# A change to a kernel

A Trainium2 kernel in Tile. Each change is traced through the code before it is run; then its result is given, and at the end why.

## The kernel

This version passes the check below. Parts that the changes do not touch are left out, as marked.

~~~python
import math
from contextlib import ExitStack
import numpy as np
import concourse.bass as bass
import concourse.tile as tile
from concourse import mybir
from concourse.masks import make_identity
from concourse._compat import with_exitstack
F32 = mybir.dt.float32
I32 = mybir.dt.int32
AF = mybir.ActivationFunctionType
ALU = mybir.AluOpType
AX = mybir.AxisListType
PSUM = bass.MemoryType.PSUM
P = 128
D = 256
H = 16
HD = 16
PW = 32
NE = 64
# ... lines 21 to 28 left out
XPW = D + NE + 1
@with_exitstack
def tile_decoder_layer(
    ctx: ExitStack,
    tc: tile.TileContext,
    x: bass.AP,
    xT: bass.AP,
# ... lines 36 to 54 left out
):
    nc = tc.nc
    B, T, _ = x.shape
    S = condT.shape[2]
    NI = T // P
    NT = B * T
    assert T == 2 * P and S <= P
    const = ctx.enter_context(tc.tile_pool(name="const", bufs=1))
    dram = ctx.enter_context(tc.tile_pool(name="dram", bufs=1, space=bass.MemoryType.DRAM))
    slots = dram.tile([NE * CAP, XPW], F32, name="slots")
# ... lines 65 to 69 left out
    def weights(src, name, now=False):
        k, m = src.shape
# ... lines 72 to 75 left out
        else:
            late.append((t, view))
        return t
    def row(src, name):
        n = src.shape[0]
# ... lines 81 to 85 left out
    cosr = const.tile([P, NI, HD], F32, name="cosr")
    sinr = const.tile([P, NI, HD], F32, name="sinr")
# ... lines 88 to 91 left out
    w_xin = weights(xin_wT, "w_xin")
    b_xqk = row(xin_b[: 2 * D], "b_xqk")
    w_xout = weights(xout_wT, "w_xout")
# ... lines 95 to 116 left out
    ones = const.tile([P, P], F32, name="ones")
    nc.gpsimd.memset(ones, 1.0)
# ... lines 119 to 129 left out
    zero = const.tile([P, XPW], F32, name="zero")
# ... lines 131 to 133 left out
    lam_v = const.tile([P, 4, HD // 2], F32, name="lam_v")
    for n, v in enumerate(lams):
        nc.scalar.dma_start(out=lam_v[:, n, :], in_=v.unsqueeze(0).to_broadcast([P, HD // 2]))
    coef = const.tile([P, 2, H], F32, name="coef")
    class InOrder:
        def __init__(self, engine):
            self.engine, self.last, self.loose = engine, [], False
        def __getattr__(self, name):
            f = getattr(self.engine, name)
            def call(*args, **kwargs):
                ins = f(*args, **kwargs)
                for before in self.last[:1] if self.loose else self.last:
                    tc.add_manual_dep(
                        ins.ins,
                        before.name,
                        mybir.DependencyInfo(
                            mybir.DependencyClass.NoSync, mybir.DependencyReason.DATA
                        ),
                        reason="program order",
                    )
                self.last = self.last + [ins.ins] if self.loose else [ins.ins]
                return ins
            return call
# ... lines 157 to 163 stand in the diff
        return trp.tile([P, 512], F32, tag="tr", name="tr")
    TB = min(512, NT)
    NQ = TB // P
    NBLK = NT // TB
# ... lines 168 to 174 stand in the diff
            )
            return t
        def gelu(hp, gT):
            act.activation(
                gT.rearrange("p f (q t) -> p f t q", q=NQ),
                hp[:, :, :TB].rearrange("p f (t q) -> p f t q", q=NQ),
                AF.Gelu_apprx_tanh,
            )
        def keep(k, q2, ps):
            if q2 == 0:
                ys[k] = ypool().tile([P, NQ, D], F32, tag="y", name="y")
            act.copy(ys[k][:, 2 * q2 : 2 * q2 + 2, :], ps)
            if 2 * q2 + 2 == NQ:
                whole.add(k)
        before = None
        loaded = {k: load(k) for k in range(2)}
        gTs = {}
        for k in range(NBLK + 1):
            for f2 in range(2):
                if k == NBLK:
                    continue
                if f2 == 0 and k + 2 < NBLK:
                    loaded[k + 2] = load(k + 2)
                if before:
                    before()
                hp = scp.tile([P, 2, 512], F32, tag="sc", name="h")
                for f in range(2):
                    f0 = (2 * f2 + f) * P
                    for c in range(D // P):
                        pe.matmul(
                            hp[:, f, :TB],
                            lhsT=w_s1[:, c, f0 : f0 + P],
                            rhs=loaded[k][:, c, :],
# ... lines 208 to 214 stand in the diff
                if k == 0:
                    continue
                if before:
                    before()
                ps = bank().rearrange("p (q d) -> p q d", q=2)
                for q in range(2):
                    for f in range(SF // P):
                        pe.matmul(
                            ps[:, q, :],
                            lhsT=gTs[k - 1, f // 2][
                                :, f % 2, (2 * q2 + q) * P : (2 * q2 + q + 1) * P
                            ],
                            rhs=w_s2[:, f, :],
                            start=(f == 0),
                            stop=(f == SF // P - 1),
                        )
                before = lambda k=k, q2=q2, ps=ps: keep(k - 1, q2, ps)
                yield
# ... lines 233 to 248 stand in the diff
                out.append(t)
            return out
        c0 = slice(HD, HD + 1)
# ... lines 252 to 261 stand in the diff
            [P, 2, H, PW],
            "pad_xk",
            1,
            [
                lambda t, g=g, s=s: t[:, s, 4 * g : 4 * g + 4, HD + 2 * g + s]
                for g in range(4)
# ... lines 268 to 274 stand in the diff
            nc.vector.memset(t, LOW)
            all_vals.append(t)
        plan = {}
        def load_late():
            for t, view in late:
                sp.dma_start(out=t, in_=view)
        def fold():
            lam_p = small.tile([P, 2, HD // 2], F32, tag="lam_p", name="lam_p", bufs=1)
            lam_q = lam_v.rearrange("p (a b) d -> p a b d", b=2)
            dve.tensor_mul(lam_p, lam_q[:, :, 0, :], lam_q[:, :, 1, :])
            lam_s = small.tile([P, 2], F32, tag="lam_s", name="lam_s", bufs=1)
            dve.tensor_reduce(lam_s, lam_p, AX.X, ALU.add)
            lam_e = small.tile([P, 2], F32, tag="lam_e", name="lam_e", bufs=1)
            act.activation(lam_e, lam_s, AF.Exp)
            lam = small.tile([P, 1], F32, tag="lam", name="lam", bufs=1)
            dve.tensor_sub(lam, lam_e[:, 0:1], lam_e[:, 1:2])
            dve.tensor_scalar(lam, lam, LAMBDA_INIT, 1.0 - LAMBDA_INIT, ALU.add, ALU.mult)
            dve.memset(coef[:, 0, :], 1.0 - LAMBDA_INIT)
            dve.tensor_copy(coef[:, 1, :], lam.to_broadcast([P, H]))
            dve.tensor_sub(lam, coef[:, 0, 0:1], coef[:, 1, 0:1])
            for n, (w, b) in enumerate(((w_out, b_out), (w_xout, b_xout))):
                ps = bank()[:, :D]
                for c in range(D // P):
                    pe.matmul(
                        ps,
                        lhsT=bv[:, n, c : c + 1].to_broadcast([P, P]),
                        rhs=w[:, c, :],
                        start=(c == 0),
                        stop=(c == D // P - 1),
                    )
                if n == 0:
                    dve.tensor_add(b, ps, b)
                else:
                    dve.scalar_tensor_tensor(b, ps, lam, b, ALU.mult, ALU.add)
        def clear(n):
            rows = slots[n * 6 * P : (n + 1) * 6 * P, :]
            sp.dma_start(
# ... lines 312 to 318 stand in the diff
        def both(v):
            return v.unsqueeze(1).to_broadcast([P, NI, v.shape[1]])
        class Batch:
            taken = None
            def __init__(self, b):
                self.b = b
                self.qk, self.v, self.xq, self.xk, self.xv, self.vals = (
                    p[b % len(p)] for p in (pad_qk, pad_v, pad_xq, pad_xk, pad_xv, all_vals)
# ... lines 327 to 352 stand in the diff
                    (9, "pre", self.add_max, "qT"),
                    (14, "av", self.values, 0),
                    (14, "av", self.values, 1),
                    (15, "pre", self.values_moved, 0),
                    (18, "av", self.values, 2),
                    (18, "av", self.values, 3),
                    (19, "pre", self.values_moved, 1),
                    (20, "mm", self.back, 0),
                    (20, "mm", self.back, 1),
                    (21, "pre", self.weigh, 0),
                    (21, "pre", self.weigh, 1),
                    (24, "mm", self.transpose, "aT", lambda: self.at),
                    (25, "pre", self.moved, "aT"),
                    (25, "mm", self.project, "aT", "o", w_out),
# ... lines 367 to 423 stand in the diff
                return out
            def transpose(self, key, src):
                src = src()
                ps = self.ps[key] = bank().rearrange("p (c t) -> p c t", c=D // P)
                for i in range(NI):
                    for c in range(D // P):
                        pe.transpose(
                            ps[:, c, i * P : (i + 1) * P], src[:, i, c * P : (c + 1) * P], ident
                        )
            def moved(self, key):
                t = self.t[key] = late_wk.tile([P, D // P, T], F32, tag="T2", name="T2")
                act.copy(t, self.ps.pop(key))
            def heads(self, key, gg, pad):
                ps = self.ps[key, gg] = bank().rearrange("p (g t) -> p g t", g=2)
                for g in range(2):
                    for i in range(NI):
                        h0 = 4 * (2 * gg + g)
                        pe.transpose(
                            ps[:, g, i * P : (i + 1) * P],
                            pad(i)[:, h0 : h0 + 4, :].rearrange("p h w -> p (h w)"),
                            ident,
# ... lines 445 to 452 stand in the diff
                ps = self.ps["max"] = bank()[:, :T]
                for i in range(NI):
                    pe.transpose(
                        ps[:, i * P : (i + 1) * P],
                        pad_mx[n][:, i].rearrange("p h w -> p (h w)"),
                        ident,
                    )
            def add_max(self, key):
                t = wk.tile([P, T], F32, tag="mT", name="mT")
                act.copy(t, self.ps.pop("max"))
                for gg in range(2):
                    q = self.t[key, gg]
                    pool.tensor_add(q, q, t.unsqueeze(1).to_broadcast([P, 2, T]))
            def project(self, key, to, w):
                srcT = self.t.pop(key)
                ps = self.ps[to] = bank().rearrange("p (i m) -> p i m", i=NI)
                for i in range(NI):
                    for c in range(D // P):
                        pe.matmul(
                            ps[:, i, :],
# ... lines 473 to 477 left out
            def stats(self, n):
                r = self.x1 if n == 1 else self.xpt
                st = small.tile([P, NI, 6], F32, tag="st", name="st")
                self.mv = small.tile([P, NI, 2], F32, tag="mv", name="mv")
                for i in range(NI):
                    dve.bn_stats(st[:, i, :], r[:, i, :D])
                    dve.bn_aggr(self.mv[:, i, :], st[:, i, :])
                rs = small.tile([P, NI], F32, tag="rs", name="rs")
                pool.tensor_scalar(rs, self.mv[:, :, 1], LN_EPS, None, ALU.add)
                self.rstd = small.tile([P, NI], F32, tag="rstd", name="rstd")
                pool.tensor_tensor(self.rstd, rs, mhalf[:, :NI], ALU.pow)
            def normalise(self, n):
                r = self.x1 if n == 1 else self.xpt
                for i in range(NI):
                    dve.tensor_scalar(
                        r[:, i, :D],
                        r[:, i, :D],
                        self.mv[:, i, 0:1],
                        self.rstd[:, i : i + 1],
                        ALU.subtract,
# ... lines 498 to 506 stand in the diff
                for c in range(D // P):
                    pe.matmul(
                        ps,
                        lhsT=self.t["xT"][:, c, i * P : (i + 1) * P],
                        rhs=w_qkv[:, c, : 2 * D],
                        start=(c == 0),
                        stop=(c == D // P - 1),
                    )
# ... lines 515 to 525 stand in the diff
                s2 = qkb.rearrange("p a (d two) -> p a two d", two=2)
                pf = self.qk[:, i].rearrange("p a h w -> p (a h) w")
                pool.tensor_sub(pf[:, :, : HD // 2], c2[:, :, 0, :], s2[:, :, 1, :])
                pool.tensor_add(pf[:, :, HD // 2 : HD], c2[:, :, 1, :], s2[:, :, 0, :])
            def bias_x(self):
                pool.tensor_add(self.xt, self.xt, both(b_out))
            def put_v(self):
                act.copy(
                    self.v[:, :, :, :HD].rearrange("p i h d -> p (i h) d"),
                    self.ps.pop("v").rearrange("p i (h d) -> p (i h) d", h=H),
                )
            def cond_load(self):
                t = self.t["c"] = wk.tile([P, D // P, S], F32, tag="cT", name="cT")
                sp.dma_start(
                    out=t, in_=condT[self.b].rearrange("(c p) s -> p c s", p=P)
                )
            def cond_project(self):
                kv = self.ps["kv"] = bank()
                for c in range(D // P):
                    pe.matmul(
                        kv[:S, :],
                        lhsT=self.t["c"][:, c, :],
                        rhs=w_xin[:, c, D:],
                        start=(c == 0),
                        stop=(c == D // P - 1),
                    )
            def put_kv(self):
                kvh = self.ps.pop("kv")[:S, :].rearrange("p (a h d) -> p a h d", a=2, h=H)
                bk = b_xqk[:S, D:].rearrange("p (h d) -> p h d", h=H)
                for s in range(2):
                    cols = slice(s * hs, (s + 1) * hs)
                    dve.tensor_add(self.xk[:S, s, :, cols], kvh[:, 0, :, cols], bk[:, :, cols])
                act.copy(self.xv[:S, :, :HD], kvh[:, 1])
            def keys_transpose(self, gg):
                ps = self.ps["k2", gg] = bank().rearrange("p (g t) -> p g t", g=4)
                for g2 in range(2):
                    for s in range(2):
                        h0 = 4 * (2 * gg + g2)
                        pe.transpose(
                            ps[:, 2 * g2 + s, :S],
                            self.xk[:S, s, h0 : h0 + 4, :].rearrange("p h w -> p (h w)"),
# ... lines 567 to 576 stand in the diff
                cross = k >= self.m2
                g, j0 = divmod(2 * (k - (self.m2 if cross else self.m1)), 4)
                sc = scp.tile([P, 2, 512], F32, tag="sc", name="sc")
                qT = self.t["yT" if cross else "qT", g // 2]
                mms = []
                for i in range(NI):
# ... lines 583 to 589 stand in the diff
                        mms.append(
                            (
                                sc[:, j, i * n : (i + 1) * n],
                                qT[rows, g % 2, i * P : (i + 1) * P],
                                rhs,
                            )
                        )
                def read():
                    if cross:
                        at = slice(HD + 2 * g, HD + 2 * g + 2)
                        dve.tensor_reduce(
                            pad_mx[1][:, :, j0 : j0 + 2, at].rearrange("p i h s -> p h i s"),
                            sc[:, :, : NI * 2 * S].rearrange(
                                "p h (i s k) -> p h i s k", i=NI, s=2
                            ),
                            AX.X,
                            ALU.max,
                            negate=True,
                        )
                    else:
                        dve.tensor_reduce(
                            pad_mx[0][:, :, j0 : j0 + 2, HD + g].rearrange("p i h -> p h i"),
                            sc.rearrange("p h (i k) -> p h i k", i=NI),
                            AX.X,
                            ALU.max,
                            negate=True,
                        )
                return mms, read
            def weights(self, k):
                cross = k >= self.e2
                g, j0 = divmod(2 * (k - (self.e2 if cross else self.e1)), 4)
                j0 = 2 - j0
                sc = scp.tile([P, 2, 512], F32, tag="sc", name="sc")
                qT = self.t["yT" if cross else "qT", g // 2]
                n = S if cross else P
                mms = []
                for kc in range(2):
# ... lines 627 to 633 stand in the diff
                def read():
                    pt = wk.tile([P, 2, 512], F32, tag="pt", name="pt", bufs=6)
                    scale = 1.0 / math.sqrt(hs) if cross else HD**-0.5
                    act.activation(pt[:n], sc[:n], AF.Exp, scale=scale)
                    self.t["pt", g, j0] = pt
                return mms, read
            def values(self, g):
                gg, g2 = divmod(g, 2)
                if g2 == 0:
                    self.ps["av"] = trp.tile([P, 2, T], F32, tag="tr", name="av")
                pts = [self.t.pop(("pt", g, j0)) for j0 in (0, 2)]
                for kc in range(NI):
                    for j in range(4):
                        pe.matmul(
                            self.ps["av"][PW * j : PW * (j + 1), g2, :],
                            lhsT=self.v[:, kc, 4 * g + j, :],
                            rhs=pts[j // 2][:, j % 2, kc * T : (kc + 1) * T],
                            start=(kc == 0),
                            stop=(kc == NI - 1),
                        )
            def values_moved(self, gg):
                ot = self.t["ot", gg] = wk.tile([P, 2, T], F32, tag="ot", name="ot", bufs=4)
                act.copy(ot, self.ps.pop("av"))
            def back(self, i):
                ps = self.ps["b", i] = bank()
                for g in range(4):
                    pe.transpose(
                        ps[:, g * P : (g + 1) * P],
                        self.t["ot", g // 2][:, g % 2, i * P : (i + 1) * P],
                        ident,
                    )
            def weigh(self, i):
                if i == 0:
                    self.at = late_wk.tile([P, NI, D], F32, tag="at", name="at")
                pw = self.ps.pop(("b", i)).rearrange("p (h w) -> p h w", h=H)
                rd = small.tile([P, H], F32, tag="rd", name="rd")
                dve.reciprocal(rd, pw[:, :, HD])
                dve.tensor_mul(
                    self.at[:, i, :].rearrange("p (h d) -> p h d", h=H),
                    pw[:, :, :HD],
# ... lines 674 to 680 stand in the diff
                for i in range(NI):
                    dve.tensor_add(
                        self.xq[:, i, :, :HD],
                        ps[:, i, :].rearrange("p (h d) -> p h d", h=H),
                        b_xqk[:, :D].rearrange("p (h d) -> p h d", h=H),
                    )
            def bias_x1(self):
                pool.tensor_add(self.x1, self.x1, both(b_xout))
            def xvalues(self, g):
                av = self.ps["av", g] = trp.tile([P, 2, T], F32, tag="tr", name="av")
                pts = [self.t.pop(("pt", g, j0)) for j0 in (0, 2)]
                for s in range(2):
                    for j in range(4):
                        pe.matmul(
                            av[PW * j : PW * (j + 1), s, :],
                            lhsT=self.xv[:S, 4 * g + j, :],
                            rhs=pts[j // 2][:S, j % 2, s * T : (s + 1) * T],
                            start=True,
                            stop=True,
                        )
            def xvalues_moved(self, g):
                ot = self.t["ot", g] = wk.tile([P, 2, T], F32, tag="ot", name="ot", bufs=4)
                act.copy(ot, self.ps.pop(("av", g)))
            def xback(self, i):
                for s in range(2):
                    ps = self.ps["xb", s] = bank()
                    for g in range(4):
                        pe.transpose(
                            ps[:, g * P : (g + 1) * P],
                            self.t["ot", g][:, s, i * P : (i + 1) * P],
                            ident,
                        )
            def xweigh(self, i):
                if i == 0:
                    self.at = late_wk.tile([P, NI, D], F32, tag="at", name="at")
                rd = small.tile([P, 2, H], F32, tag="rd2", name="rd2")
                parts = late_wk.tile([P, 2, D], F32, tag="parts", name="parts", bufs=1)
                for s in range(2):
                    pw = self.ps.pop(("xb", s)).rearrange("p (h w) -> p h w", h=H)
                    dve.reciprocal(rd[:, s, :], pw[:, :, HD])
                    dve.tensor_mul(rd[:, s, :], rd[:, s, :], coef[:, s, :])
                    dve.tensor_mul(
                        parts[:, s, :].rearrange("p (h d) -> p h d", h=H),
                        pw[:, :, :HD],
                        rd[:, s, :].unsqueeze(2).to_broadcast([P, H, HD]),
# ... lines 726 to 732 stand in the diff
            def router(self):
                lg = self.ps["lg"] = bank()[:, : NI * NE].rearrange("p (i e) -> p i e", i=NI)
                srcT = self.t.pop("x2T")
                for i in range(NI):
                    for c in range(D // P):
                        pe.matmul(
                            lg[:, i, :],
                            lhsT=srcT[:, c, i * P : (i + 1) * P],
                            rhs=w_router[:, c, :],
                            start=(c == 0),
                            stop=(c == D // P - 1),
                        )
            def sigmoid(self):
                act.activation(self.ps["lg"], self.ps["lg"], AF.Exp, scale=-1.0)
            def route(self, n):
                if n == 0:
                    self.sg = small.tile([P, NI, NE], F32, tag="sg", name="sg")
                sg, vl = self.sg, self.vals
                if n == 0:
                    dve.tensor_scalar(sg, self.ps.pop("lg"), 1.0, None, ALU.add)
# ... lines 753 to 783 left out
                else:
# ... lines 785 to 788 left out
                    dve.tensor_mul(
                        self.xpt[:, :, D : D + NE], sg, tot.unsqueeze(2).to_broadcast([P, NI, NE])
                    )
            def places(self):
                ps = self.ps["k"] = bank()[:, : NI * NE]
                for k, (w, src) in enumerate(((before_it, self.sel), (ones, self.count))):
# ... lines 795 to 801 left out
            def keys(self):
                ps = self.ps.pop("k").rearrange("p (i e) -> p i e", i=NI)
                self.has = small.tile([P, NI, NE], F32, tag="has", name="has", bufs=1)
# ... lines 805 to 807 left out
                self.key = small.tile([P, NI, NE], F32, tag="key", name="key", bufs=1)
                dve.tensor_sub(
                    self.key, place.unsqueeze(1).to_broadcast([P, NI, NE]), ps
                )
            def slots_of(self):
                dve.tensor_mul(self.key, self.key, self.has)
                top = small.tile([P, NI, 8], F32, tag="top", name="top")
                for i in range(NI):
                    dve.max(top[:, i, :], self.key[:, i, :])
                self.slot = small.tile([P, NI, 8], I32, tag="slot", name="slot")
# ... lines 818 to 820 left out
            def dispatch(self, i, j):
                pool.loose = True
                ins = pool.indirect_dma_start(
                    out=slots[:, :],
                    out_offset=bass.IndirectOffsetOnAxis(ap=self.slot[:, i, j : j + 1], axis=0),
                    in_=self.xpt[:, i, :],
# ... lines 827 to 829 left out
                )
                pool.loose = False
                tc.declare_no_dep(ins.ins, group="dispatch", reason="distinct rows")
                tc.add_to_no_dep_group("dispatch", ins.ins)
            def store(self):
                cols = slice(self.b * T, (self.b + 1) * T)
                sp.dma_start(
                    out=x2T_d[:, cols].rearrange("(c p) t -> p c t", p=P), in_=self.t["x2T"]
                )
                sp.dma_start(
                    out=acc[0][cols, :].rearrange("(i p) d -> p i d", p=P),
                    in_=self.xpt[:, :, :D],
                )
                sp.dma_start(
                    out=acc[1][cols, :].rearrange("(i p) d -> p i d", p=P),
                    in_=zero[:, :D].unsqueeze(1).to_broadcast([P, NI, D]),
                )
        batches = [Batch(b) for b in range(B)]
        ypools = []
        pieces = shared(lambda: ypools[0])
        def run(tick, part):
# ... lines 851 to 860 stand in the diff
                    pairs.append(bt.weights(k))
            for n in range(2):
                for mms, _ in pairs:
                    for dst, lhsT, rhs in mms[2 * n : 2 * n + 2]:
                        pe.matmul(dst, lhsT=lhsT, rhs=rhs, start=True, stop=True)
            for _, read in pairs:
# ... lines 867 to 873 stand in the diff
    with ExitStack() as two:
        four = two.enter_context(tc.tile_pool(name="four", bufs=10))
        wk = two.enter_context(tc.tile_pool(name="wk2", bufs=2))
        small = two.enter_context(tc.tile_pool(name="small2", bufs=3))
        ypool = two.enter_context(tc.tile_pool(name="ypool", bufs=NBLK))
        ypools.append(ypool)
        EG = 4
        START = 7
        def rows_of(eg):
            xs = wk.tile([CAP, EG, XPW], F32, tag="xs", name="xs", bufs=4)
            sp.dma_start(
                out=xs,
                in_=slots[eg * EG * CAP : (eg + 1) * EG * CAP, :].rearrange(
                    "(e s) d -> s e d", s=CAP
                ),
            )
            return xs
        def tokens_of(eg):
            code = xs_of[eg][:, :, D + NE]
            empty = small.tile([CAP, EG], F32, tag="empty", name="empty")
# ... lines 894 to 896 left out
            idx = small.tile([CAP, EG], I32, name=f"idx{eg}", bufs=1)
# ... lines 898 to 906 left out
        class Pair:
            def __init__(self, n):
                self.es = (2 * n, 2 * n + 1)
            def turn(self):
# ... lines 911 to 918 left out
            def turned(self):
                self.xsT = wk.tile([P, 2, D // P, CAP], F32, tag="xsT", name="xsT")
# ... lines 921 to 932 left out
            def gelu(self):
                self.hT = wk.tile([P, 2, CAP], F32, tag="hT", name="hT")
# ... lines 935 to 945 left out
            def scatter(self):
                ye = wk.tile([CAP, 2, D], F32, tag="ye", name="ye", bufs=6)
# ... lines 948 to 965 left out
        class Last:
            def __init__(self, k):
                self.k = k
                self.rows = slice(k * TB, (k + 1) * TB)
            def fetch(self):
                self.sums = []
                for n in range(2):
                    a = four.tile([P, NQ, D], F32, tag="four", name=f"a{n}")
                    sp.dma_start(
                        out=a, in_=acc[n][self.rows, :].rearrange("(p q) d -> p q d", q=NQ)
                    )
                    self.sums.append(a)
            def add(self):
                pool.tensor_add(self.sums[0], self.sums[0], self.sums[1])
            def stats(self):
# ... lines 981 to 995 left out
            def put(self):
# ... lines 997 to 1005 left out
                sp.dma_start(
                    out=flat[self.rows, :].rearrange("(p q) d -> p q d", q=NQ), in_=o
# ... lines 1008 to 1013 left out
        slot = steps = 0
# ... lines 1015 to 1024 left out
        while more or steps < NBLK + 3:
# ... lines 1026 to 1045 left out
            if slot >= END and (steps == 0 or steps > NBLK or steps - 1 in whole):
                for part, behind in (
                    (Last.add, 0),
                    (Last.stats, 1),
                    (Last.scale, 1),
                    (Last.put, 2),
                ):
                    if part is Last.add:
                        for k in range(0 if steps == 0 else steps + 2, min(steps + 3, NBLK)):
                            last[k].fetch()
                    if 0 <= steps - behind < NBLK:
                        part(last[steps - behind])
                steps += 1
            if 0 <= n < NP:
                pairs[n].turn()
# ... lines 1061 to 1067 left out
def _rotary(seq):
    freqs = np.power(
        np.float32(10000.0), np.arange(0, HD, 2, dtype=np.float32) / np.float32(HD)
# ... lines 1071 to 1073 left out
def kernel(**inputs):
# ... lines 1075 to 1077 left out
    cos, sin = _rotary(a["x"].shape[1])
    named = {
        "x": a["x"],
        "xT": a["x"].transpose(0, 2, 1),
# ... lines 1082 to 1088 left out
        "xin_wT": a["L0_xattn_in_proj_weight"].T,
        "xin_b": a["L0_xattn_in_proj_bias"],
        "xout_wT": a["L0_xattn_out_proj_weight"].T,
# ... lines 1092 to 1096 left out
        "router_wT": a["L0_ffn_router_weight"].T,
# ... lines 1098 to 1100 left out
        "sw1T": a["L0_ffn_sw1"].T,
        "sw2T": a["L0_ffn_sw2"].T,
# ... lines 1103 to 1105 left out
    for name, v in named.items():
        v = np.ascontiguousarray(v)
        arrays[f"in_{name}"] = v
        aps[name] = nc.dram_tensor(
            f"in_{name}", v.shape, mybir.dt.from_np(v.dtype), kind="ExternalInput"
        ).ap()
    out = nc.dram_tensor("out_0", a["x"].shape, F32, kind="ExternalOutput").ap()
# ... lines 1113 to 1117 left out
~~~

## The check

Each version is built for the chip and then run in the instruction-level simulator with its race detector on. The run must end, and the outputs must be finite and agree with the reference within bounds. A version can fail by a data race, a semaphore race, a deadlock, NaN or inf, wrong values, a read of memory that it has not written, or a refusal by the build. The simulator fills memory that was never written with NaN and refuses most reads of bytes that still belong to an earlier tile. Tile gives a tile its slot at its first write; tiles of one tag take their slots in the order in which the code first writes them, while other ready work may be reordered; a deadlock over slots is found when the kernel is built.

## Change 1, to the kernel above

~~~diff
--- before.py
+++ after.py
@@ -157,7 +157,7 @@
     pe, dve, act, pool, sp = (
         InOrder(e) for e in (nc.tensor, nc.vector, nc.scalar, nc.gpsimd, nc.sync)
     )
-    ffn = ctx.enter_context(tc.tile_pool(name="ffn", bufs=2))
+    ffns = []
     scp = ctx.enter_context(tc.tile_pool(name="scp", bufs=2, space=PSUM))
     trp = ctx.enter_context(tc.tile_pool(name="trp", bufs=4, space=PSUM))
     def bank():
@@ -168,7 +168,7 @@
     ys, whole = {}, set()
     def shared(ypool):
         def load(k):
-            t = ffn.tile([P, D // P, TB], F32, tag="x2T", name="x2T", bufs=3)
+            t = ffns[0].tile([P, D // P, TB], F32, tag="x2T", name="x2T", bufs=3)
             sp.dma_start(
                 out=t,
                 in_=x2T_d[:, k * TB : (k + 1) * TB].rearrange("(c p) t -> p c t", p=P),
@@ -208,7 +208,7 @@
                             start=(c == 0),
                             stop=(c == D // P - 1),
                         )
-                gT = gTs[k, f2] = ffn.tile([P, 2, TB], F32, tag="gT", name="gT", bufs=4)
+                gT = gTs[k, f2] = ffns[0].tile([P, 2, TB], F32, tag="gT", name="gT", bufs=4)
                 before = lambda hp=hp, gT=gT: gelu(hp, gT)
                 yield
             for q2 in range(NQ // 2):
@@ -233,16 +233,19 @@
         before()
         yield
     with ExitStack() as one:
+        early_end = ExitStack()
+        early = early_end.enter_context(tc.tile_pool(name="early", bufs=2, side="right"))
         pads = one.enter_context(tc.tile_pool(name="pads", bufs=1))
         wk = one.enter_context(tc.tile_pool(name="wk", bufs=2))
         late_wk = one.enter_context(tc.tile_pool(name="late_wk", bufs=2))
         small = one.enter_context(tc.tile_pool(name="small", bufs=2))
         hs = HD // 2
         TICKS = 16
-        def padded(shape, name, n, ones=()):
+        AHEAD = min(5, B)
+        def padded(shape, name, n, ones=(), pool=pads):
             out = []
             for i in range(n):
-                t = pads.tile(shape, F32, name=f"{name}{i}")
+                t = pool.tile(shape, F32, name=f"{name}{i}", bufs=1)
                 nc.gpsimd.memset(t, 0.0)
                 for view in ones:
                     nc.vector.memset(view(t), 1.0)
@@ -252,10 +255,11 @@
         pad_qk = padded(
             [P, NI, 2, H, PW],
             "pad_qk",
-            1,
+            2,
             [lambda t, g=g: t[:, :, 1, 4 * g : 4 * g + 4, HD + g] for g in range(4)],
+            pool=early,
         )
-        pad_v = padded([P, NI, H, PW], "pad_v", 2, [lambda t: t[:, :, :, c0]])
+        pad_v = padded([P, NI, H, PW], "pad_v", 2, [lambda t: t[:, :, :, c0]], pool=early)
         pad_mx = padded([P, NI, 4, PW], "pad_mx", 2)
         pad_xq = padded([P, NI, H, PW], "pad_xq", 1)
         pad_xk = padded(
@@ -268,7 +272,7 @@
                 for s in range(2)
             ],
         )
-        pad_xv = padded([P, H, PW], "pad_xv", 2, [lambda t: t[:, :, c0]])
+        pad_xv = padded([P, H, PW], "pad_xv", 4, [lambda t: t[:, :, c0]])
         all_vals = []
         for i in range(2):
             t = small.tile([P, NI, NE + 8], F32, name=f"vals{i}", bufs=1)
@@ -312,7 +316,7 @@
                 out=rows.rearrange("(p j) d -> p j d", p=P),
                 in_=zero.unsqueeze(1).to_broadcast([P, 6, XPW]),
             )
-        plan[-18, "pre"] = [(load_late, ())]
+        plan[-14, "pre"] = [(load_late, ())]
         for n in range(NE * CAP // (6 * P)):
             plan[6 + n, "pre"] = [(clear, (n,))]
         plan[-3, "mm"] = [(fold, ())]
@@ -327,26 +331,34 @@
                 )
                 self.ps = {}
                 self.t = {}
-                self.m1, self.e1, self.m2, self.e2 = 0, 10, 40, 50
-                for tick, part, f, *args in self.steps():
-                    plan.setdefault((TICKS * b + tick, part), []).append((f, args))
+                turn = B - AHEAD
+                blocks = (
+                    b if b < AHEAD else AHEAD + 1 + 2 * (b - AHEAD),
+                    AHEAD + 2 * b if b <= turn else AHEAD + turn + b,
+                )
+                self.start, self.cross = (TICKS // 2 * n for n in blocks)
+                self.m1, self.e1, self.m2, self.e2 = (
+                    t + k for t in (self.start, self.cross) for k in (0, 10)
+                )
+                for begin, steps in ((self.start, self.steps()), (self.cross, self.steps_x())):
+                    for tick, part, f, *args in steps:
+                        plan.setdefault((begin + tick, part), []).append((f, args))
             def steps(self):
-                b = self.b
-                out = [
-                    (-19, "pre", self.load),
+                return [
+                    (-15, "pre", self.load),
                     (-13, "mm", self.project_qk, 0),
                     (-12, "pre", self.rotate, 0),
                     (-11, "mm", self.project_qk, 1),
                     (-10, "pre", self.rotate, 1),
-                    (-9, "mm", self.project_v),
-                    (-8, "pre", self.put_v),
+                    (7, "mm", self.project_v),
+                    (8, "pre", self.put_v),
                     (-4, "mm", self.heads, "kT", 0, lambda i: self.qk[:, i, 1]),
                     (-4, "mm", self.heads, "kT", 1, lambda i: self.qk[:, i, 1]),
                     (-3, "pre", self.heads_moved, "kT", 0),
                     (-3, "pre", self.heads_moved, "kT", 1),
                     (-3, "mm", self.heads, "qT", 0, lambda i: self.qk[:, i, 0]),
                     (-2, "pre", self.heads_moved, "qT", 0),
-                    (-2, "pre", self.bias_x),
+                    (14, "post", self.bias_x),
                     (0, "mm", self.heads, "qT", 1, lambda i: self.qk[:, i, 0]),
                     (1, "pre", self.heads_moved, "qT", 1),
                     (8, "mm", self.turn_max, 0),
@@ -367,57 +379,61 @@
                     (26, "pre", self.residual_1),
                     (26, "post", self.stats, 1),
                     (27, "post", self.normalise, 1),
-                    (29, "mm", self.transpose, "x1T", lambda: self.x1),
-                    (31, "pre", self.moved, "x1T"),
-                    (31, "mm", self.project, "x1T", "q", w_xin[:, :, :D]),
-                    (32, "pre", self.put_q),
-                    (32, "pre", self.bias_x1),
-                    (32, "mm", self.heads, "yT", 0, lambda i: self.xq[:, i]),
-                    (34, "pre", self.heads_moved, "yT", 0),
-                    (36, "mm", self.heads, "yT", 1, lambda i: self.xq[:, i]),
-                    (37, "pre", self.heads_moved, "yT", 1),
-                    (20, "pre", self.cond_load),
-                    (27, "mm", self.cond_project),
-                    (28, "pre", self.put_kv),
-                    (31, "mm", self.keys_transpose, 0),
-                    (32, "pre", self.keys_moved, 0),
-                    (33, "mm", self.keys_transpose, 1),
-                    (34, "pre", self.keys_moved, 1),
-                    (48, "mm", self.turn_max, 1),
-                    (49, "pre", self.add_max, "yT"),
-                    (54, "av", self.xvalues, 0),
-                    (54, "av", self.xvalues, 1),
-                    (55, "pre", self.xvalues_moved, 0),
-                    (55, "pre", self.xvalues_moved, 1),
-                    (58, "av", self.xvalues, 2),
-                    (58, "av", self.xvalues, 3),
-                    (59, "pre", self.xvalues_moved, 2),
-                    (59, "pre", self.xvalues_moved, 3),
-                    (60, "mm", self.xback, 0),
-                    (61, "pre", self.xweigh, 0),
-                    (61, "mm", self.xback, 1),
-                    (62, "pre", self.xweigh, 1),
-                    (64, "mm", self.transpose, "bT", lambda: self.at),
-                    (65, "pre", self.moved, "bT"),
-                    (65, "mm", self.project, "bT", "o", w_xout),
-                    (66, "pre", self.residual_2),
-                    (66, "post", self.stats, 2),
-                    (67, "post", self.normalise, 2),
-                    (68, "mm", self.transpose, "x2T", lambda: self.xpt),
-                    (69, "pre", self.moved, "x2T"),
-                    (69, "pre", self.store),
-                    (72, "mm", self.router),
-                    (73, "pre", self.sigmoid),
-                    (73, "post", self.route, 0),
-                    (75, "post", self.route, 1),
-                    (77, "post", self.route, 2),
-                    (79, "post", self.route, 3),
-                    (80, "post", self.route, 4),
-                    (81, "mm", self.places),
-                    (82, "pre", self.keys),
-                    (82, "post", self.slots_of),
+                    (8, "pre", self.load_x),
                 ]
-                ticks = iter((83, 83, 85, 87, 90, 91, 91, 92, 92, 93, 95, 95))
+            def steps_x(self):
+                out = [
+                    (-11, "mm", self.transpose, "x1T", lambda: self.x1),
+                    (-9, "pre", self.moved, "x1T"),
+                    (-9, "mm", self.project, "x1T", "q", w_xin[:, :, :D]),
+                    (-8, "pre", self.put_q),
+                    (-8, "pre", self.bias_x1),
+                    (-8, "mm", self.heads, "yT", 0, lambda i: self.xq[:, i]),
+                    (-6, "pre", self.heads_moved, "yT", 0),
+                    (-4, "mm", self.heads, "yT", 1, lambda i: self.xq[:, i]),
+                    (-3, "pre", self.heads_moved, "yT", 1),
+                    (-20, "pre", self.cond_load),
+                    (-13, "mm", self.cond_project),
+                    (-12, "pre", self.put_kv),
+                    (-9, "mm", self.keys_transpose, 0),
+                    (-8, "pre", self.keys_moved, 0),
+                    (-7, "mm", self.keys_transpose, 1),
+                    (-6, "pre", self.keys_moved, 1),
+                    (8, "mm", self.turn_max, 1),
+                    (9, "pre", self.add_max, "yT"),
+                    (14, "av", self.xvalues, 0),
+                    (14, "av", self.xvalues, 1),
+                    (15, "pre", self.xvalues_moved, 0),
+                    (15, "pre", self.xvalues_moved, 1),
+                    (18, "av", self.xvalues, 2),
+                    (18, "av", self.xvalues, 3),
+                    (19, "pre", self.xvalues_moved, 2),
+                    (19, "pre", self.xvalues_moved, 3),
+                    (20, "mm", self.xback, 0),
+                    (21, "pre", self.xweigh, 0),
+                    (21, "mm", self.xback, 1),
+                    (22, "post", self.xweigh, 1),
+                    (24, "mm", self.transpose, "bT", lambda: self.at),
+                    (25, "pre", self.moved, "bT"),
+                    (25, "mm", self.project, "bT", "o", w_xout),
+                    (26, "pre", self.residual_2),
+                    (26, "post", self.stats, 2),
+                    (27, "post", self.normalise, 2),
+                    (28, "mm", self.transpose, "x2T", lambda: self.xpt),
+                    (29, "pre", self.moved, "x2T"),
+                    (29, "pre", self.store),
+                    (32, "mm", self.router),
+                    (33, "pre", self.sigmoid),
+                    (33, "post", self.route, 0),
+                    (35, "post", self.route, 1),
+                    (37, "post", self.route, 2),
+                    (39, "post", self.route, 3),
+                    (40, "post", self.route, 4),
+                    (41, "mm", self.places),
+                    (42, "pre", self.keys),
+                    (42, "post", self.slots_of),
+                ]
+                ticks = iter((43, 43, 45, 47, 50, 51, 51, 52, 52, 53, 55, 55))
                 for j in range(TOPK):
                     for i in range(NI):
                         out.append((next(ticks), "post", self.dispatch, i, j))
@@ -445,8 +461,8 @@
                         )
             def heads_moved(self, key, gg):
                 tag = "kT" if key == "kT" else "qT"
-                t = self.t[key, gg] = wk.tile(
-                    [P, 2, T], F32, tag=tag, name=tag, bufs=4 if tag == "kT" else 6
+                t = self.t[key, gg] = (early if tag == "kT" else wk).tile(
+                    [P, 2, T], F32, tag=tag, name=tag, bufs=6
                 )
                 act.copy(t, self.ps.pop((key, gg)))
             def turn_max(self, n):
@@ -498,9 +514,10 @@
                         ALU.mult,
                     )
             def load(self):
-                t = self.t["xT"] = wk.tile([P, D // P, T], F32, tag="xT", name="xT")
+                t = self.t["xT"] = early.tile([P, D // P, T], F32, tag="xT", name="xT", bufs=3)
                 sp.dma_start(out=t, in_=xT[self.b].rearrange("(c p) t -> p c t", p=P))
-                self.xt = wk.tile([P, NI, D], F32, tag="xt", name="xt", bufs=3)
+            def load_x(self):
+                self.xt = early.tile([P, NI, D], F32, tag="xt", name="xt", bufs=3)
                 sp.dma_start(out=self.xt, in_=x[self.b].rearrange("(i p) d -> p i d", p=P))
             def project_qk(self, i):
                 ps = self.ps["qk", i] = bank()
@@ -515,11 +532,11 @@
             def project_v(self):
                 self.project("xT", "v", w_qkv[:, :, 2 * D :])
             def rotate(self, i):
-                qkb = wk.tile([P, 2 * H, HD], F32, tag="qkb", name="qkb")
+                qkb = early.tile([P, 2 * H, HD], F32, tag="qkb", name="qkb")
                 dve.tensor_add(
                     qkb.rearrange("p a d -> p (a d)"), self.ps.pop(("qk", i)), b_qk
                 )
-                rc = wk.tile([P, 2 * H, HD], F32, tag="rc", name="rc", bufs=1)
+                rc = early.tile([P, 2 * H, HD], F32, tag="rc", name="rc", bufs=1)
                 pool.tensor_mul(rc, qkb, cosr[:, i : i + 1, :].to_broadcast([P, 2 * H, HD]))
                 pool.tensor_mul(qkb, qkb, sinr[:, i : i + 1, :].to_broadcast([P, 2 * H, HD]))
                 c2 = rc.rearrange("p a (d two) -> p a two d", two=2)
@@ -567,10 +584,9 @@
                             ident[:S, :S],
                         )
             def keys_moved(self, gg):
-                if gg == 0:
-                    self.kT2 = wk.tile([P, 4, 2, S], F32, tag="kT2", name="kT2")
+                t = self.t["kT2", gg] = wk.tile([P, 2, 2, S], F32, tag="kT2", name="kT2", bufs=6)
                 act.copy(
-                    self.kT2[:, 2 * gg : 2 * gg + 2].rearrange("p g s k -> p (g s) k"),
+                    t.rearrange("p g s k -> p (g s) k"),
                     self.ps.pop(("k2", gg))[:, :, :S],
                 )
             def maxima(self, k):
@@ -583,7 +599,7 @@
                     for j in range(2):
                         rows = slice(PW * (j0 + j), PW * (j0 + j + 1))
                         if cross:
-                            rhs = self.kT2[rows, g].rearrange("p s k -> p (s k)")
+                            rhs = self.t["kT2", g // 2][rows, g % 2].rearrange("p s k -> p (s k)")
                         else:
                             rhs = self.t["kT", g // 2][rows, g % 2, :]
                         n = 2 * S if cross else T
@@ -627,7 +643,7 @@
                     for j in range(2):
                         rows = slice(PW * (j0 + j), PW * (j0 + j + 1))
                         if cross:
-                            lhsT = self.kT2[rows, g, kc, :]
+                            lhsT = self.t["kT2", g // 2][rows, g % 2, kc, :]
                         else:
                             lhsT = self.t["kT", g // 2][rows, g % 2, kc * P : (kc + 1) * P]
                         mms.append((sc[:n, j, kc * T : (kc + 1) * T], lhsT, qT[rows, g % 2, :]))
@@ -674,7 +690,7 @@
                     rd.unsqueeze(2).to_broadcast([P, H, HD]),
                 )
             def residual_1(self):
-                self.x1 = late_wk.tile([P, NI, D], F32, tag="x1", name="x1", bufs=3)
+                self.x1 = late_wk.tile([P, NI, D], F32, tag="x1", name="x1", bufs=5)
                 dve.tensor_add(self.x1, self.ps.pop("o"), self.xt)
             def put_q(self):
                 ps = self.ps.pop("q")
@@ -726,7 +742,7 @@
                     )
                 pool.tensor_sub(self.at[:, i, :], parts[:, 0, :], parts[:, 1, :])
             def residual_2(self):
-                self.xpt = late_wk.tile([P, NI, XPW], F32, tag="xpt", name="xpt")
+                self.xpt = late_wk.tile([P, NI, XPW], F32, tag="xpt", name="xpt", bufs=3)
                 own = rank[:, NI * self.b : NI * (self.b + 1)]
                 act.copy(self.xpt[:, :, D + NE :], own.unsqueeze(2))
                 dve.tensor_add(self.xpt[:, :, :D], self.ps.pop("o"), self.x1)
@@ -851,10 +867,13 @@
             for f, args in plan.pop((tick, part), ()):
                 f(*args)
         for tick in range(min(plan)[0], max(plan)[0] + 1):
+            if tick == batches[-1].start + 30:
+                early_end.close()
+                ffns.append(ctx.enter_context(tc.tile_pool(name="ffn", bufs=2, side="right")))
             run(tick, "pre")
             pairs = []
             for bt in batches:
-                k = tick - TICKS * bt.b
+                k = tick
                 if bt.m1 <= k < bt.m1 + 8 or bt.m2 <= k < bt.m2 + 8:
                     pairs.append(bt.maxima(k))
                 if bt.e1 <= k < bt.e1 + 8 or bt.e2 <= k < bt.e2 + 8:
@@ -867,7 +886,7 @@
                 read()
             run(tick, "av")
             run(tick, "mm")
-            if tick - TICKS * (B - 1) in (60, 64, 67, 71):
+            if tick - batches[-1].cross in (20, 24, 27, 31):
                 next(pieces)
             run(tick, "post")
         assert not plan
~~~

### Trace

1. Hunks in order.
- `ffn` becomes the list `ffns`, filled later; `x2T` (3 slots) and `gT` (4 slots) come from it.
- New right-side pool `early`; `AHEAD = min(5, B)`; `padded` gains `pool`.
- `pad_qk` goes 1 to 2, `pad_v` moves to `early`, `pad_xv` goes 2 to 4.
- `load_late` moves to -14. Self and cross attention get separate starts, `self.start` and `self.cross`, in units of 8 ticks; `steps` is split.
- `project_v`, `bias_x` and `load_x` move later; `xweigh(1)` moves to "post".
- `kT` has 6 slots, `xT` 3, `xt` 3, `kT2` is split in two with 6 slots, `x1` has 5, `xpt` 3.
- `early` closes at `batches[-1].start + 30`, then `ffn` opens; the `pieces` ticks follow `cross`.

2. Timeline. B is not printed, but `loaded = {k: load(k) for k in range(2)}` with TB = 512 and T = 256 suggests B >= 4. For B = 8, turn = 3. Starts are 0, 8, 16, 24, 32, 48, 64, 80 and crosses are 40, 56, 72, 88, 96, 104, 112, 120. No two blocks coincide, so each tick holds at most one `maxima` and one `weights`. From b = turn on, `AHEAD + turn + b` spaces crosses by 8 ticks, five in a row: 88 to 120. For B = 4, crosses are 32, 40, 48, 56, also 8 apart. The former spacing was 16.

3. Early pool lifetime. Do any of its tiles outlive the close at `start + 30` of the last batch? `kT` is last read by weights at start+17, `pad_v` by `values` at 18 and `xt` by `residual_1` at 26. All precede 30. `ffns[0]` is first needed by `next(pieces)` at cross+20, tick 140 against a close at 110 for B = 8. The pool exists by then.

4. Space. `early` holds pad_qk 16 KiB, pad_v 8, kT 12, xT 6, xt 6, qkb 4, rc 2: 54 KiB, and the later ffn needs 12 + 16 = 28 KiB in that room. The left side gains roughly pad_xv 4, x1 4, xpt 2.5 and kT2 up to 4 KiB. Against the old 28 KiB ffn being overlaid, growth is near nothing; the full total cannot be formed.

5. Pads reused at spacing 8. `pad_qk` for b+2 is rewritten at start+16-12 = start+4, after the last `heads` at 0. `pad_v` is rewritten at start+24, after values at 18. `pad_xq` is rewritten at cross+0, after `heads` at -4. `pad_xk` is rewritten at -4, after `keys_transpose` at -7. `pad_xv` with four is rewritten at 32-12 = 20, after 18. These close.

6. `pad_mx`: does the next batch overwrite a maximum before it is used? At tick 8, batch 1's `maxima` runs `read()` before `run(tick, "mm")` performs batch 0's `turn_max`. So `pad_mx[0][:, :, 0:2, HD]` holds batch 1's maxima for heads 0 and 1. This value is only a per-row, per-head shift in the exponent: it is added to q in row HD+g, where the key holds 1.0. The same shifted exponentials form the numerator and the ones column `c0` that `dve.reciprocal(rd, pw[:, :, HD])` divides by, so it cancels. Only a very large difference between the two maxima would overflow. It is an odd reuse, without a shown wrong result.

7. Slots in the simpler tags. `kT`: the fourth batch writes at 24-3 = 21, after 17. `xT`: the fourth at 24-15 = 9, after `project_v` at 7. `xt`: the fourth at 32, after 26. `qT`: a fourth cross block writes at 18, after 17. `kT2`: the fourth block's first half is written at 16; the first block's first half was last read at e+3 = 13. `slot` (2): the third at 58, after dispatch at 55. `sg` (2): the third at 49, after 40. `x1` (5): for B = 8, writes are at 26, 34, 42, 50, 58, 74, 90, 106; the first three releases are at 66, 82, 98, each 8 ticks ahead of the sixth, seventh and eighth writes. All close.

8. PSUM around `xweigh(1)` at "post". At tick c+22 the two `xb` banks are live while the next block's `xvalues` 0 and 1 (its +14) take two more: four, equal to `trp` bufs=4. The two `xb` banks are freed in that tick's "post". No cycle here.

9. `xpt` with `bufs=3`. It is first written by `act.copy(self.xpt[:, :, D + NE :], ...)` in `residual_2` at cross+26 "pre". Its last reader is `dispatch`, `in_=self.xpt[:, i, :]`, with ticks `43, 43, 45, 47, 50, 51, 51, 52, 52, 53, 55, 55`. With c the cross of batch turn, writes come at c+26, c+34, c+42 and c+50. The fourth needs the first tile's slot, but that tile is still read at c+51 to c+55. Before the change the third tile of two slots was written at 32+26 = 58, after 55.

10. Is that only a delay, or a cycle? The fourth batch's `stats(2)` is at c+50 "post" and runs `dve.bn_stats(..., r[:, i, :D])` on the new xpt, then `pool.tensor_scalar(rs, self.mv...)` and `pool.tensor_tensor(self.rstd, ...)`. These pool instructions are issued before the first batch's dispatches of c+51 onward.

Does `pool.loose` release the dispatches from that order? In loose mode a dispatch takes a dependency on `self.last[:1]`, the last strict instruction on pool. `stats` is strict, so its `rstd`, or a strict instruction after it, is what a later dispatch must follow. `declare_no_dep` joins only the group "dispatch"; nothing printed removes that edge or the tile's release.

The ring is: act.copy to the fourth xpt waits for the first xpt's release; that waits for dispatch at c+51 and later; that follows pool `rstd` of the fourth batch; that needs `bn_aggr`, hence `bn_stats`, hence the fourth xpt, whose slot comes with act.copy.

11. Does TOPK spoil this? Its value is left out. Twelve ticks with NI = 2 match TOPK = 6; any TOPK of 3 or more puts a dispatch at c+51. Only 2 or less would escape. For B = 8, c = 88: batch 6 writes xpt at tick 138 while batch 3 dispatches until 143.

12. Weighing. The shift reuse in `pad_mx` is harmless by cancellation, and space is near neutral. The `xpt` ring holds on every schedule, because the manual dependencies fix pool order, and a deadlock over slots is found when the kernel is built. The forecast is a deadlock from three `xpt` slots where cross blocks run 8 ticks apart and need four.

Verdict before the run: it deadlocks (chance of passing: 8 in 100).

### Result

The version deadlocked.

~~~text
DeadlockException: Deadlock detected!
Tile xpt_19341 (needed by I-19342, InstTensorCopy from kernel.py::144) is waiting for a slot of tag 'xpt' (without tag= or offset=, a tile's tag is its name) of pool 'late_wk' (bufs=3); all of that tag's slots are held by xpt_18565, xpt_18834, xpt_19112.
If the tiles on a line above must be live at the same time, raise bufs= for their tag or give some of them another tag.
  line 1133, in kernel: with tile.TileContext(nc) as tc:
~~~

## Trying a fix

Steps 9 and 10 of the trace found this. The fourth xpt, xpt_19341 in the message, waits while xpt_18565, xpt_18834 and xpt_19112 hold all three slots. The repair has to supply a fourth slot, since a tile lives from cross+26 to cross+55 and crosses are 8 ticks apart.

~~~diff
--- before.py
+++ after.py
@@ -743,5 +743,5 @@
                 pool.tensor_sub(self.at[:, i, :], parts[:, 0, :], parts[:, 1, :])
             def residual_2(self):
-                self.xpt = late_wk.tile([P, NI, XPW], F32, tag="xpt", name="xpt", bufs=3)
+                self.xpt = late_wk.tile([P, NI, XPW], F32, tag="xpt", name="xpt", bufs=4)
                 own = rank[:, NI * self.b : NI * (self.b + 1)]
                 act.copy(self.xpt[:, :, D + NE :], own.unsqueeze(2))
~~~

With four slots the fifth xpt is first written at cross+58, after the first tile's last dispatch at cross+55, so the ring is gone. The fourth slot costs 2 x 321 x 4 = 2568 bytes per partition in late_wk before padding, and the full space total cannot be formed. Other tags, recounted at 8 ticks (qT, kT and kT2 with six, x1 with five), just fit. Space and left-out route tiles remain the main risks. Chance of passing: 80 in 100.

The patched version passed the check.

The run confirms four `xpt` slots and that the space suffices; it does not confirm the margins of other tags, and the version was not run on a chip. The patch cures the fault for the check, gives up no overlap, and costs one slot's bytes. "crosses are 8 apart" does not hold throughout: for B = 8, 40, 56, 72 and 88 are 16 apart. The end at cross+55 is inferred from the printed ticks, with TOPK left out.

## Why change 1 failed

The deciding rule is that a tag's slot is reused only after the last use of the tile that holds it. The build's message shows it: the fourth tile waits because all of the tag's `bufs` slots are held. The `InOrder` edges turn the wait into a ring. Before the change the `TICKS` spacing of 16 kept the third write of two slots behind the last dispatch, so the default two were enough.

On a chip. The build stops while the instructions are being ordered, so no program exists and nothing reaches a chip.

The trace in hindsight. The forecast was right. Steps 9 and 10 decided it, and they hold.

Step 7 holds on a recount of `x1`: the releases at 66, 82 and 98 come from `residual_2` at crosses 40, 56 and 72 plus 26.

Step 8 counts one bank too few for B = 8. With c = 88, batch 7's `transpose` of `x1T` at its -11, tick 109, holds a `trp` bank until `moved` at tick 111. So five banks are wanted at c+22, and one `xvalues` tile must wait for a release. `xweigh(1)` gives that release without needing the waiting tile, so "No cycle here" stands.

B and TOPK are left out: step 2 takes B = 8 as an example, and step 11 infers TOPK from twelve ticks. The deadlock, and its end with a fourth slot, settle the doubt of step 11. Step 6 names only overflow; a large difference the other way could make every exponential of a row underflow to zero, and the reciprocal of their sum would not be finite. The patched version keeps that reuse and passed, which eases both doubts for the check's inputs alone.

To carry over. When a schedule moves batches closer together, recount for each tag the tick of the write that reuses a slot against the last read of the old tile, and check whether forced program order on an engine puts that read behind work on the new tile.
